# A change to a kernel

A Trainium2 kernel in Tile. Each change is traced through the code before it is run; then its result is given, and at the end why.

## The kernel

This version passes the check below. Parts that the changes do not touch are left out, as marked.

~~~python
import math
from collections import deque
from contextlib import ExitStack
import concourse.bass as bass
import concourse.tile as tile
from concourse import mybir
from concourse._compat import with_exitstack
F32 = mybir.dt.float32
BF = mybir.dt.bfloat16
I32 = mybir.dt.int32
U16 = mybir.dt.uint16
U32 = mybir.dt.uint32
AF = mybir.ActivationFunctionType
OP = mybir.AluOpType
AX = mybir.AxisListType
DVE = mybir.EngineType.DVE
PSUM = bass.MemoryType.PSUM
DRAM = bass.MemoryType.DRAM
P = 128
D = 256
HEADS = 4
HD = 32
NE = 8
EPS = 1e-5
SLOPE = 0.01
G = 4
RING = 16
W = D + 1
AHEAD = 8
MSGS = 32
STOP = object()
@with_exitstack
def gps_kernel(ctx: ExitStack, tc: tile.TileContext, x, src, dst, wlr, bl, wq, wk, wv,
               w_out, b_out, rw, w1, b1, w2, b2, out):
    nc = tc.nc
    N = x.shape[0]
    E = src.shape[0]
    NB = (N + P - 1) // P
    tail = N - (NB - 1) * P
    EP = max(p for p in range(1, P + 1) if E % p == 0)
    EC = E // EP
    NCH = max(c for c in range(1, 6) if EC % c == 0)
    CW = EC // NCH
    NS = (E + NB * (P - 1)) // P
    groups = [(b, min(G, NB - b)) for b in range(0, NB, G)]
    falling = [(max(NB - r - G, 0), min(G, NB - r)) for r in range(0, NB, G)]
    NG = len(groups)
    NC = (NS + P - 1) // P
    FAR = 1 << 21
    def ends_by(r):
        p = 1 - math.sqrt((NB - r) * P / (NB * P)) if r < NB else 1.0
        spread = math.sqrt(E * p * (1 - p)) / P
        return int(E * p / P + r / 2 + 4.5 * math.hypot(spread, math.sqrt(r / 12)) + 2)
    due = [min(ends_by(min(r + G, NB)), NS) for r in range(0, NB, G)]
    consts = ctx.enter_context(tc.tile_pool(name="consts", bufs=1))
    dram = ctx.enter_context(tc.tile_pool(name="dram", bufs=1, space=DRAM))
    edges = dram.tile([E + P, 2], I32, name="edges")
    y_tab = [dram.tile([NB * P, D], F32, name=f"y{i}") for i in range(3)]
    z_tab = [dram.tile([NB * P, D], F32, name=f"z{i}") for i in range(3)]
    q_tab = dram.tile([P, NB * P], F32, name="q_tab")
    def rows(t, b, n):
        return t[b * P:(b + n) * P, :].rearrange("(j p) d -> p j d", p=P)
    def load_x(t, b, n):
        if b + n < NB or tail == P:
            nc.sync.dma_start(t[:, :n, :], rows(x, b, n))
            return
        nc.vector.memset(t, 0.0)
        if n > 1:
            nc.sync.dma_start(t[:, :n - 1, :], rows(x, b, n - 1))
        nc.sync.dma_start(t[:tail, n - 1, :], x[N - tail:N, :])
    def spread(t):
        return bass.AP(tensor=t.tensor, offset=t.offset,
                       ap=[[0, P], [D, t.shape[0]], [1, D]])
    diff = consts.tile([P, P], I32, name="diff")
    nc.gpsimd.iota(diff, pattern=[[1, P]], base=0, channel_multiplier=-1)
    ident = consts.tile([P, P], F32, name="ident")
    nc.vector.tensor_scalar(ident, diff, 0.0, None, op0=OP.is_equal)
    cols = consts.tile([P, P], F32, name="cols")
    nc.gpsimd.iota(cols, pattern=[[1, P]], base=0, channel_multiplier=0,
                   allow_small_or_imprecise_dtypes=True)
    ones = consts.tile([P, P], F32, name="ones")
    nc.vector.memset(ones, 1.0)
    due_sb = consts.tile([1, NG], F32, name="due_sb")
    for g in range(NG):
        nc.gpsimd.memset(due_sb[:, g:g + 1], float(due[g]))
    eps = consts.tile([P, 1], F32, name="eps")
    nc.vector.memset(eps, EPS)
    bl_sb = consts.tile([P, 3, D], F32, name="bl_sb")
    bo_sb = consts.tile([P, 1, D], F32, name="bo_sb")
    cw_sb = consts.tile([P, D], F32, name="cw_sb")
    slot_stack = ctx.enter_context(ExitStack())
    slotp = slot_stack.enter_context(tc.tile_pool(name="slotp", bufs=1, side="right"))
    where = slotp.tile([1, NS], I32, name="where")
    other = slotp.tile([1, 1], I32, name="other")
    src_of = slotp.tile([P, NC * P], I32, name="src_of")
    dst_of = slotp.tile([P, NC * P], F32, name="dst_of")
    def layer_norm(pool, o, t, n):
        st = pool.tile([P, G, nc.vector.BN_STATS_DIM], F32, name="st")
        mv = pool.tile([P, G, nc.vector.BN_AGGR_DIM], F32, name="mv")
        for j in range(n):
            nc.vector.bn_stats(st[:, j, :], t[:, j, :])
            nc.vector.bn_aggr(mv[:, j, :], st[:, j, :])
        rs = pool.tile([P, G], F32, name="rs")
        nc.scalar.activation(rs[:, :n], mv[:, :n, 1], AF.Sqrt, bias=eps)
        nc.vector.reciprocal(rs[:, :n], rs[:, :n])
        for j in range(n):
            nc.vector.tensor_scalar(o[:, j, :], t[:, j, :], mv[:, j, 0:1], rs[:, j:j + 1],
                                    op0=OP.subtract, op1=OP.mult)
    def linear(psum, bufs, pool, layer, w, hT, b, n):
        for j in range(n):
            if j % 2 == 0:
                yz = pool.tile([P, 2, 2 * D], F32, name="yz")
            p = psum.tile([P, 2 * D], F32, name="p_mm", tag="p_mm", bufs=bufs)
            for k in range(2):
                nc.tensor.matmul(p, hT[:, k, j * P:(j + 1) * P], w[:, k, :],
                                 start=(k == 0), stop=(k == 1))
            nc.scalar.copy(yz[:, j % 2, :D], p[:, :D])
            nc.vector.tensor_add(yz[:, j % 2, D:], p[:, D:], bl_sb[:, layer, :])
            if j % 2 == 1 or j == n - 1:
                m = j % 2 + 1
                nc.sync.dma_start(rows(y_tab[layer], b + j + 1 - m, m), yz[:, :m, :D])
                nc.sync.dma_start(rows(z_tab[layer], b + j + 1 - m, m), yz[:, :m, D:])
            yield
    with ExitStack() as first:
        keep = first.enter_context(tc.tile_pool(name="keep", bufs=1))
        sort = first.enter_context(tc.tile_pool(name="sort", bufs=1))
        work = first.enter_context(tc.tile_pool(name="work", bufs=2))
        psum = first.enter_context(tc.tile_pool(name="psum1", bufs=1, space=PSUM))
        blk = sort.tile([EP, EC], BF, name="blk")
        val = sort.tile([EP, EC, 2], I32, name="val")
        def blocks_of(o, t, lo):
            nc.vector.tensor_scalar(lo, t, P - 1, None, op0=OP.bitwise_and)
            nc.vector.tensor_scalar(t, t, 7, None, op0=OP.logical_shift_right)
            nc.vector.tensor_scalar(o, t, float(NB), None, op0=OP.min)
            nc.vector.scalar_tensor_tensor(t, o, float(P), lo, op0=OP.mult, op1=OP.add)
        for c in range(NCH):
            s = slice(c * CW, (c + 1) * CW)
            dst_i = work.tile([EP, CW], I32, name="dst_i", tag="t0")
            nc.sync.dma_start(dst_i, dst.rearrange("(p c) -> p c", p=EP)[:, s])
            src_i = work.tile([EP, CW], I32, name="src_i", tag="t1")
            nc.scalar.dma_start(src_i, src.rearrange("(p c) -> p c", p=EP)[:, s])
            lo = work.tile([EP, CW], I32, name="lo", tag="t2", bufs=1)
# ... lines 143 to 145 left out
        fill = sort.tile([P, 2], I32, name="fill")
# ... lines 147 to 151 left out
        nxt_i = sort.tile([EP, 1], I32, name="nxt_i")
        nc.vector.memset(nxt_i, FAR)
        nc.sync.dma_start(nxt_i[:EP - 1], dst.rearrange("(p c) -> p c", p=EP)[1:, 0:1])
        nxt = sort.tile([EP, 1], BF, name="nxt")
        nxt_lo = sort.tile([EP, 1], I32, name="nxt_lo")
        blocks_of(nxt, nxt_i, nxt_lo)
        falls = sort.tile([EP, NCH + 1], F32, name="falls")
        for c in range(NCH):
            s = slice(c * CW, min((c + 1) * CW, EC - 1))
            less = work.tile([EP, CW], BF, name="less", tag="eq")
# ... lines 162 to 165 left out
        fall = sort.tile([EP, 1], F32, name="fall")
        nc.vector.tensor_reduce(fall, falls, AX.X, OP.max)
        p_fall = psum.tile([1, 1], F32, name="p_fall", tag="p_sm")
        nc.tensor.matmul(p_fall, fall, ones[:EP, 0:1], start=True, stop=True)
        fall_i = sort.tile([1, 1], I32, name="fall_i")
# ... lines 171 to 173 left out
        def place_all():
            n_of = sort.tile([EP, NCH, NB + 1], F32, name="n_of")
            for c in range(NCH):
                for b in range(NB + 1):
                    eq = work.tile([EP, CW], BF, name="eq0", tag="eq")
# ... lines 179 to 181 left out
            n_all = sort.tile([EP, NB + 1], F32, name="n_all")
# ... lines 183 to 186 left out
            upper = sort.tile([P, P], F32, name="upper")
            nc.vector.tensor_scalar(upper, diff, 0.0, None, op0=OP.is_gt)
            p_tot = psum.tile([P, NB + 1], F32, name="p_tot", tag="p_sm")
            nc.tensor.matmul(p_tot, ones[:EP, :], n_all, start=True, stop=True)
            ends = sort.tile([EP, NB + 1], F32, name="ends_e")
            nc.vector.tensor_tensor_scan(ends, ones[:EP, :NB + 1], p_tot[:EP], 0.0,
                                         op0=OP.mult, op1=OP.add)
            base = [sort.tile([EP, NB + 1], F32, name=f"base{c}") for c in range(NCH)]
            nc.vector.tensor_sub(base[0], ends, p_tot[:EP])
            nc.vector.tensor_scalar(base[0], base[0], -1.0, None, op0=OP.add)
            p_ear = psum.tile([P, NB + 1], F32, name="p_ear", tag="p_sm")
# ... lines 198 to 201 left out
            ones_w = sort.tile([EP, CW], U16, name="ones_w")
            nc.vector.memset(ones_w, 1)
            for c in range(NCH):
                s = slice(c * CW, (c + 1) * CW)
                pos = work.tile([EP, CW], F32, name="pos", tag="t0")
                nc.vector.memset(pos, 0.0)
                for b in range(NB + 1):
                    eq = work.tile([EP, CW], U16, name="eq", tag="eq")
                    nc.vector.tensor_scalar(eq, blk[:, s], float(b), None, op0=OP.is_equal)
                    run = work.tile([EP, CW], F32, name="run", tag="t1")
# ... lines 212 to 214 left out
                at = work.tile([EP, CW], I32, name="at", tag="t2", bufs=1)
# ... lines 216 to 228 left out
        NK = (E + P - 1) // P
        first_of = sort.tile([P, 1], F32, name="first_of")
        nc.gpsimd.iota(first_of, pattern=[[0, 1]], base=0, channel_multiplier=P,
                       allow_small_or_imprecise_dtypes=True)
        first_r = sort.tile([P, NB + 1], F32, name="first_r")
        nc.gpsimd.iota(first_r, pattern=[[P, NB + 1]], base=0, channel_multiplier=0,
                       allow_small_or_imprecise_dtypes=True)
        KC = (NK + P - 1) // P
        samp_i = sort.tile([P, KC], I32, name="samp_i")
# ... lines 238 to 243 left out
        samp = sort.tile([P, KC], F32, name="samp")
        nc.vector.tensor_copy(samp, samp_i)
        p_lt = psum.tile([P, 1], F32, name="p_lt", tag="p_sm")
        for c in range(KC):
            past = work.tile([P, NB + 1], F32, name="past_s", tag="past_c")
# ... lines 249 to 251 left out
        row0 = sort.tile([NB + 1, 1], F32, name="row0")
        nc.vector.tensor_scalar(row0, p_lt[:NB + 1], -1.0, 0.0, op0=OP.add, op1=OP.max)
        nc.vector.tensor_scalar(row0, row0, float(P), None, op0=OP.mult)
        row_i = sort.tile([NB + 1, 1], I32, name="row_i")
        nc.vector.tensor_copy(row_i, row0)
        near = sort.tile([NB + 1, P, 2], I32, name="near")
# ... lines 258 to 260 left out
        start_c = sort.tile([P, 1], F32, name="start_c")
        nc.vector.memset(start_c, 0.0)
        near_lt = sort.tile([NB + 1, P], F32, name="near_lt")
# ... lines 264 to 266 left out
        turn_i = sort.tile([P, NB + 1], I32, name="turn_i")
        nc.gpsimd.iota(turn_i, pattern=[[1, NB + 1]], base=-NB, channel_multiplier=1)
        turn = sort.tile([P, NB + 1], F32, name="turn")
        nc.vector.tensor_scalar(turn, turn_i, 0.0, None, op0=OP.is_equal)
        p_st = psum.tile([P, NB + 1], F32, name="p_st", tag="p_sm")
        nc.tensor.matmul(p_st, start_c.to_broadcast([P, P]), turn, start=True, stop=True)
        starts = sort.tile([P, NB + 1], F32, name="starts")
        nc.vector.tensor_copy(starts, p_st)
        n_i = sort.tile([P, NB], I32, name="n_i")
# ... lines 276 to 278 left out
        slots = sort.tile([P, NB], F32, name="slots")
        nc.vector.tensor_copy(slots, n_i)
        ends = sort.tile([P, NB], F32, name="ends")
        nc.vector.tensor_tensor_scan(ends, ones[:, :NB], slots, 0.0, op0=OP.mult, op1=OP.add)
        shift = sort.tile([P, NB], F32, name="shift")
# ... lines 284 to 286 left out
        step = sort.tile([P, NB], F32, name="step")
        nc.vector.memset(step[:, NB - 1:], float(FAR))
        nc.vector.tensor_sub(step[:, :NB - 1], shift[:, 1:], shift[:, :NB - 1])
        p_en = psum.tile([P, P], F32, name="p_en", tag="p_sm")
        nc.tensor.transpose(p_en[:NB, :], ends, ident)
        end_c = sort.tile([NB, 1], F32, name="end_c")
        nc.vector.tensor_copy(end_c, p_en[:NB, 0:1])
        for s0 in range(0, NS, 512):
            n = min(512, NS - s0)
            nums = work.tile([NB, 512], F32, name="nums", bufs=1)
            nc.gpsimd.iota(nums, pattern=[[1, 512]], base=s0, channel_multiplier=0,
                           allow_small_or_imprecise_dtypes=True)
            past = work.tile([NB, 512], F32, name="past", bufs=1)
            nc.vector.tensor_scalar(past, nums, end_c, None, op0=OP.is_ge)
            p_blk = psum.tile([1, 512], F32, name="p_blk", tag="p_sm")
# ... lines 302 to 304 left out
        late = sort.tile([1, 2 * NG], F32, name="late")
# ... lines 306 to 314 left out
        any_late = sort.tile([1, 1], F32, name="any_late")
        nc.vector.tensor_reduce(any_late, late, AX.X, OP.max)
        nc.vector.tensor_copy(other, any_late)
        slot_no = sort.tile([P, NC], F32, name="slot_no")
        nc.gpsimd.iota(slot_no, pattern=[[P, NC]], base=0, channel_multiplier=1,
                       allow_small_or_imprecise_dtypes=True)
        for c in range(NC):
            past = work.tile([P, NB], F32, name="past_c")
            nc.vector.tensor_scalar(past, ends, slot_no[:, c:c + 1], None, op0=OP.is_le)
            of = work.tile([P, 2], F32, name="of")
# ... lines 325 to 331 left out
            of_i = work.tile([P, 1], I32, name="of_i")
# ... lines 333 to 335 left out
            got = work.tile([P, P, 2], I32, name="got")
# ... lines 337 to 339 left out
            got_f = work.tile([P, 2, P], F32, name="got_f")
# ... lines 341 to 343 left out
            for t, to in ((0, src_of), (1, dst_of)):
                p_t = psum.tile([P, P], F32, name="p_t", tag="p_mm", bufs=5)
                nc.tensor.transpose(p_t, got_f[:, t, :], ident)
                nc.vector.tensor_copy(to[:, c * P:(c + 1) * P], p_t)
        wlr0 = keep.tile([P, 2, 2 * D], F32, name="wlr0")
        nc.scalar.dma_start(wlr0, wlr[:, 0])
        wq_sb = keep.tile([P, 2, HEADS * HD], F32, name="wq_sb")
        nc.scalar.dma_start(wq_sb, wq)
        wkv_sb = keep.tile([P, 2, 2, HEADS * HD], F32, name="wkv_sb")
        nc.scalar.dma_start(wkv_sb[:, :, 0, :], wk)
        nc.scalar.dma_start(wkv_sb[:, :, 1, :], wv)
        wo_sb = keep.tile([P, D], F32, name="wo_sb")
        nc.scalar.dma_start(wo_sb, w_out)
        key = keep.tile([P, NB, P], F32, name="key")
        value = keep.tile([P, NB, P + 1], F32, name="value")
        nc.vector.memset(value[:, :, P:], 1.0)
        tops = keep.tile([P, NG], F32, name="tops")
        for g, (b, n) in enumerate(groups):
            valid = min(N - b * P, n * P)
            xt = work.tile([P, G, D], F32, name="xt")
            load_x(xt, b, n)
            layer_norm(work, xt, xt, n)
            p_tr = psum.tile([P, 2, G * P], F32, name="p_tr", tag="p_tr")
# ... lines 367 to 370 left out
            xT = work.tile([P, 2, G * P], F32, name="xT")
            nc.scalar.copy(xT[:, :, :n * P], p_tr[:, :, :n * P])
            p_k = psum.tile([P, 2 * D], F32, name="p_k", tag="p_mm", bufs=5)
# ... lines 374 to 377 left out
            p_q = psum.tile([P, 2 * D], F32, name="p_q", tag="p_mm", bufs=5)
# ... lines 379 to 381 left out
            qT = work.tile([P, G * P], F32, name="qT")
            nc.scalar.activation(qT[:, :n * P], p_q[:, :n * P], AF.Copy, scale=HD ** -0.5)
            nc.scalar.dma_start(q_tab[:, b * P:(b + n) * P], qT[:, :n * P])
            for j in range(n):
                p_kv = psum.tile([P, 2, P], F32, name="p_kv", tag="p_mm", bufs=5)
# ... lines 387 to 393 left out
        top = keep.tile([P, 1], F32, name="top")
        nc.vector.reduce_max(top, tops, axis=AX.X)
        p_top = psum.tile([P, P], F32, name="p_top", tag="p_sm")
        nc.tensor.transpose(p_top, top.to_broadcast([P, P]), ident)
        top_r = keep.tile([P, 1, P], F32, name="top_r")
        nc.vector.tensor_copy(top_r[:, 0, :], p_top)
        p_ctx = psum.tile([P, P + 1], F32, name="p_ctx", tag="p_sm")
# ... lines 401 to 410 left out
        rsum = keep.tile([P, 1], F32, name="rsum")
        nc.vector.reciprocal(rsum, p_ctx[:, P:])
        ctx_bd = keep.tile([P, P], F32, name="ctx_bd")
# ... lines 414 to 417 left out
        p_ct = psum.tile([P, P], F32, name="p_ct", tag="p_sm")
        nc.tensor.transpose(p_ct, ctx_bd, ident)
        ctx_t = keep.tile([P, P], F32, name="ctx_t")
        nc.vector.tensor_copy(ctx_t, p_ct)
        p_cw = psum.tile([P, D], F32, name="p_cw", tag="p_sm")
        nc.tensor.matmul(p_cw, ctx_t, wo_sb, start=True, stop=True)
        nc.vector.tensor_copy(cw_sb, p_cw)
    def slot(layer, s, at, to_of, msgs, work, psum):
        w = W if layer == 0 else D
        msg = msgs[s % len(msgs)]
        nc.gpsimd.indirect_dma_start(
            out=msg[:, :D], out_offset=None, in_=y_tab[layer],
            in_offset=bass.IndirectOffsetOnAxis(ap=src_of[:, s:s + 1], axis=0))
        hot = work.tile([P, P], F32, name="hot", bufs=4)
        nc.vector.tensor_scalar(hot, cols, dst_of[:, s:s + 1], None, op0=OP.is_equal)
        p = psum.tile([P, W], F32, name="p_agg", bufs=2)
        nc.tensor.matmul(p[:, :w], hot, msg[:, :w], start=True, stop=True)
        to = to_of[:, bass.ds(at, w)]
        nc.vector.tensor_add(to, to, p[:, :w])
    def addresses(s, n, held):
        _, at = nc.values_load_multi_w_load_instructions(
            where[0:1, s:min(s + AHEAD, n)], engines=[DVE], min_val=0,
            max_val=(held - 1) * W, skip_runtime_bounds_check_because="clamped above")
        return at
    def finish(layer, b, n, sums, inv, work):
        r0 = NB - b - n
        if layer == 0:
            nc.vector.tensor_scalar(inv[:, r0:r0 + n], sums[:, :n, D], 1.0, None, op0=OP.max)
            nc.vector.reciprocal(inv[:, r0:r0 + n], inv[:, r0:r0 + n])
        h = work.tile([P, G, D], F32, name="h")
        nc.sync.dma_start(h[:, :n, :], rows(z_tab[layer], b, n))
        for j in range(n):
            i = n - 1 - j
            nc.vector.scalar_tensor_tensor(h[:, j, :], sums[:, i, :D],
                                           inv[:, r0 + i:r0 + i + 1], h[:, j, :],
                                           op0=OP.mult, op1=OP.add)
        nc.vector.memset(sums if layer == 0 else sums[:, :n, :D], 0.0)
        if layer == 2:
            nc.sync.dma_start(rows(z_tab[2], b, n), h[:, :n, :])
            return None
        nc.vector.scalar_tensor_tensor(h[:, :n, :], h[:, :n, :], SLOPE, h[:, :n, :],
                                       op0=OP.mult, op1=OP.max)
        return h
    def products(layer, b, n, h, wlr12, work, psum):
        hT = work.tile([P, 2, G * P], F32, name="hT")
        for k in range(2):
            p_tr = psum.tile([P, G * P], F32, name="p_tr2", tag="p_tr", bufs=1)
            for j in range(n):
                nc.tensor.transpose(p_tr[:, j * P:(j + 1) * P], h[:, j, k * P:(k + 1) * P], ident)
            nc.scalar.copy(hT[:, k, :n * P], p_tr[:, :n * P])
            yield
        yield from linear(psum, 2, work, layer + 1, wlr12[:, layer], hT, b, n)
    def softmaxed(b, n, e):
        work, psum = e.work, e.psum
        xt = work.tile([P, G, D], F32, name="x3")
        load_x(xt, b, n)
        o = work.tile([P, G, D], F32, name="o3")
        nc.sync.dma_start(o[:, :n, :], rows(z_tab[2], b, n))
        qT = work.tile([P, G * P], F32, name="q3")
        nc.sync.dma_start(qT[:, :n * P], q_tab[:, b * P:(b + n) * P])
        yield
        nc.vector.tensor_add(xt[:, :n, :], xt[:, :n, :], bo_sb.to_broadcast([P, n, D]))
        low = work.tile([P, G], F32, name="low")
        nc.vector.tensor_reduce(low[:, :n], o[:, :n, :], AX.X, OP.max, negate=True)
        tot = work.tile([P, G], F32, name="tot")
        for j in range(n):
            ex = work.tile([P, D], F32, name="ex", bufs=1)
# ... lines 485 to 487 left out
        yield
        nc.vector.tensor_sub(low[:, :n], low[:, :n], tot[:, :n])
        for j in range(n):
            p_mix = psum.tile([P, D], F32, name="p_mix", tag="p_sm")
            nc.tensor.matmul(p_mix, qT[:, j * P:(j + 1) * P], cw_sb, start=True, stop=True)
            nc.vector.scalar_tensor_tensor(o[:, j, :], o[:, j, :], low[:, j:j + 1], p_mix,
                                           op0=OP.add, op1=OP.add)
        nc.vector.tensor_add(xt[:, :n, :], xt[:, :n, :], o[:, :n, :])
        yield
        layer_norm(work, o, xt, n)
        yield
        tT = work.tile([P, 2, G * P], F32, name="tT")
        for k in range(2):
            p_tr = psum.tile([P, G * P], F32, name="p_tr3", tag="p_tr", bufs=1)
# ... lines 502 to 504 left out
        nc.vector.tensor_add(xt[:, :n, :], xt[:, :n, :], o[:, :n, :])
        yield
        p_r = psum.tile([P, G, NE], F32, name="p_r", tag="p_sm")
# ... lines 508 to 511 left out
        lg = work.tile([P, G, NE], F32, name="lg")
        nc.vector.tensor_copy(lg[:, :n], p_r[:, :n])
        mx = work.tile([P, G, 1], F32, name="mx")
# ... lines 515 to 517 left out
        yield
        v8 = work.tile([P, G, NE], F32, name="v8")
        i8 = work.tile([P, G, NE], U32, name="i8")
# ... lines 521 to 523 left out
        i8f = work.tile([P, G, NE], F32, name="i8f")
        nc.vector.tensor_copy(i8f[:, :n], i8[:, :n])
        den = work.tile([P, G, 1], F32, name="den")
# ... lines 527 to 529 left out
        comb = work.tile([P, G, NE], F32, name="comb")
        pick = work.tile([P, G, NE], F32, name="pick")
# ... lines 532 to 538 left out
        yield
        p_c = psum.tile([G * NE, P], F32, name="p_c", tag="p_sm")
        nc.tensor.transpose(p_c[:n * NE], comb[:, :n].rearrange("p j e -> p (j e)"), ident)
        combT = work.tile([G * NE, P], F32, name="combT")
        nc.vector.tensor_copy(combT[:n * NE], p_c[:n * NE])
        for j in range(n):
            p_b = psum.tile([P, D], F32, name="p_b", tag="p_sm")
            nc.tensor.matmul(p_b, combT[:n * NE], e.b2[:n * NE, j, :], start=True, stop=True)
            nc.vector.tensor_add(xt[:, j, :], xt[:, j, :], p_b)
        e.made[b] = xt, tT, comb
    def experts(b, n, e):
        work, psum = e.work, e.psum
        xt, tT, comb = e.made.pop(b)
        for i in range(NE):
            hT = work.tile([P, 2, G * P], F32, name="hT3")
            for m in range(2):
                p_h = psum.tile([P, G * P], F32, name="p_h", tag="p_mm", bufs=2)
                for k in range(2):
                    nc.tensor.matmul(p_h[:, :n * P], e.w1[:, i, k, m * P:(m + 1) * P],
                                     tT[:, k, :n * P], start=(k == 0), stop=(k == 1))
                nc.scalar.activation(hT[:, m, :n * P], p_h[:, :n * P], AF.Gelu,
                                     bias=e.b1[:, i, m:m + 1])
                yield
            for j in range(n):
                p_y = psum.tile([P, D], F32, name="p_y", bufs=2)
                for m in range(2):
                    nc.tensor.matmul(p_y, hT[:, m, j * P:(j + 1) * P], e.w2[:, i, m, :],
                                     start=(m == 0), stop=(m == 1))
                nc.vector.scalar_tensor_tensor(xt[:, j, :], p_y, comb[:, j, i:i + 1], xt[:, j, :],
                                               op0=OP.mult, op1=OP.add)
                if j % 2 == 1 or j == n - 1:
                    yield
        if b + n < NB or tail == P:
            nc.sync.dma_start(rows(out, b, n), xt[:, :n, :])
        else:
            if n > 1:
                nc.sync.dma_start(rows(out, b, n - 1), xt[:, :n - 1, :])
            nc.sync.dma_start(out[N - tail:N, :], xt[:tail, n - 1, :])
    class Experts:
        def __init__(self, big, work, psum):
            self.work, self.psum, self.made = work, psum, {}
            self.w1 = big.tile([P, NE, 2, D], F32, name="w1_sb")
            self.w2 = big.tile([P, NE, 2, D], F32, name="w2_sb")
            self.rw = big.tile([P, 2, NE], F32, name="rw_sb")
            nc.scalar.dma_start(self.rw, rw)
            self.b1 = big.tile([P, NE, 2], F32, name="b1_sb")
            nc.scalar.dma_start(self.b1, b1)
            self.b2 = big.tile([G * NE, G, D], F32, name="b2_sb")
            nc.vector.memset(self.b2, 0.0)
            for j in range(G):
                nc.scalar.dma_start(self.b2[j * NE:(j + 1) * NE, j, :], b2)
            for e in range(NE):
                nc.scalar.dma_start(self.w1[:, e], w1[:, e])
                nc.scalar.dma_start(self.w2[:, e], w2[:, e])
    def open_pool(stack, name, **kw):
        return stack.enter_context(tc.tile_pool(name=name, **{"bufs": 1, **kw}))
    def take_messages(lists, n):
        msgs = [lists.tile([P, W], F32, name=f"msg{i}") for i in range(n)]
        for msg in msgs:
            nc.vector.memset(msg[:, D:], 1.0)
        return msgs
    def one_by_one():
        with ExitStack() as stack:
            aggp = open_pool(stack, "agg")
            agg = aggp.tile([P, NB * W], F32, name="agg")
            aggv = agg.rearrange("p (b w) -> p b w", w=W)
            inv = aggp.tile([P, NB], F32, name="inv")
            nc.vector.memset(agg, 0.0)
            nc.vector.tensor_scalar(where, where, float(W), None, op0=OP.mult)
            with ExitStack() as inner:
                lists = open_pool(inner, "lists")
                work = open_pool(inner, "work2", bufs=2)
                psum = open_pool(inner, "psum2", space=PSUM)
                wlr12 = lists.tile([P, 2, 2, 2 * D], F32, name="wlr12")
                nc.sync.dma_start(wlr12, wlr[:, 1:])
                msgs = take_messages(lists, 8)
                for layer in range(3):
                    for s in range(NS):
                        if s % AHEAD == 0:
                            at = addresses(s, NS, NB)
                        slot(layer, s, at[s % AHEAD], agg, msgs, work, psum)
                    for b, n in falling:
                        r0 = NB - b - n
                        h = finish(layer, b, n, aggv[:, r0:r0 + n], inv, work)
                        if layer < 2:
                            for _ in products(layer, b, n, h, wlr12, work, psum):
                                pass
            with ExitStack() as inner:
                e = Experts(open_pool(inner, "big"), open_pool(inner, "work3", bufs=2),
                            open_pool(inner, "psum3", space=PSUM))
                for b, n in falling:
                    for _ in softmaxed(b, n, e):
                        pass
                    for _ in experts(b, n, e):
                        pass
    def on_the_way():
        with ExitStack() as stack:
            lists = open_pool(stack, "lists_w")
            work = open_pool(stack, "work_w", bufs=2)
            psum = open_pool(stack, "psum_w", space=PSUM)
            ring = lists.tile([P, RING * W], F32, name="ring")
            rings = ring.rearrange("p (b w) -> p b w", w=W)
            inv = lists.tile([P, NB], F32, name="inv_w")
            nc.vector.memset(ring, 0.0)
            nc.vector.tensor_scalar(where, where, RING - 1, None, op0=OP.bitwise_and)
            nc.vector.tensor_scalar(where, where, float(W), None, op0=OP.mult)
            wlr12 = lists.tile([P, 2, 2, 2 * D], F32, name="wlr12_w")
            nc.sync.dma_start(wlr12, wlr[:, 1:])
            msgs = take_messages(lists, MSGS)
            e = Experts(lists, work, psum)
            for layer in range(3):
                heads, tails, credit = deque(), deque(), 0.0
                def advance():
                    if layer < 2:
                        if heads and next(heads[0], STOP) is STOP:
                            heads.popleft()
                        return
                    if tails and next(tails[0], STOP) is STOP:
                        tails.popleft()
                    if heads and len(tails) < 2:
                        if next(heads[0][0], STOP) is STOP:
                            tails.append(experts(*heads.popleft()[1], e))
                g = 0
                for s in range(due[-1]):
                    if s % AHEAD == 0:
                        at = addresses(s, due[-1], RING)
                    slot(layer, s, at[s % AHEAD], ring, msgs, work, psum)
                    while g < NG and due[g] == s + 1:
                        b, n = falling[g]
                        i = (g * G) % RING
                        h = finish(layer, b, n, rings[:, i:i + n], inv, work)
                        heads.append(products(layer, b, n, h, wlr12, work, psum) if layer < 2
                                     else (softmaxed(b, n, e), (b, n)))
                        g += 1
                    advance()
                while heads or tails:
                    advance()
# ... lines 676 to 680 left out
    slot_stack.close()
def arrange(i):
    import numpy as np
    a = {k: np.asarray(v) for k, v in i.items()}
    def halves(w):
        return np.ascontiguousarray(np.swapaxes(w.reshape(2, P, *w.shape[1:]), 0, 1))
    gnn = [[a[f"L0_gnn_{t}{n}"] for t in ("Wl", "bl", "Wr")] for n in range(3)]
# ... lines 688 to 707 left out
def kernel(**inputs):
    import concourse.bacc as bacc
    from concourse.bass_utils import run_bass_kernel_spmd
    arrays = arrange(inputs)
    nc = bacc.Bacc("TRN2", target_bir_lowering=False, num_devices=1)
    args = [nc.dram_tensor(f"in_{k}", v.shape, mybir.dt.from_np(v.dtype), kind="ExternalInput").ap()
            for k, v in arrays.items()]
    out = nc.dram_tensor("out", arrays["x"].shape, F32, kind="ExternalOutput").ap()
    with tile.TileContext(nc) as tc:
        gps_kernel(tc, *args, out)
    r = run_bass_kernel_spmd(nc, [{f"in_{k}": v for k, v in arrays.items()}], core_ids=[0])
    return r.results[0]["out"]
~~~

## The check

Each version is built for the chip and then run in the instruction-level simulator with its race detector on. The run must end, and the outputs must be finite and agree with the reference within bounds. A version can fail by a data race, a semaphore race, a deadlock, NaN or inf, wrong values, a read of memory that it has not written, or a refusal by the build. The simulator fills memory that was never written with NaN and refuses most reads of bytes that still belong to an earlier tile. Tile gives a tile its slot at its first write; tiles of one tag take their slots in the order in which the code first writes them, while other ready work may be reordered; a deadlock over slots is found when the kernel is built.

## Change 1, to the kernel above

~~~diff
--- before.py
+++ after.py
@@ -28,7 +28,7 @@
 W = D + 1
 AHEAD = 8
 MSGS = 32
-STOP = object()
+SHARE = (1.2, 1.2, 1.05)
 @with_exitstack
 def gps_kernel(ctx: ExitStack, tc: tile.TileContext, x, src, dst, wlr, bl, wq, wk, wv,
                w_out, b_out, rw, w1, b1, w2, b2, out):
@@ -107,6 +107,14 @@
             nc.vector.tensor_scalar(o[:, j, :], t[:, j, :], mv[:, j, 0:1], rs[:, j:j + 1],
                                     op0=OP.subtract, op1=OP.mult)
     def linear(psum, bufs, pool, layer, w, hT, b, n):
+        yz, late = None, None
+        def evict(j, yz, p):
+            nc.scalar.copy(yz[:, j % 2, :D], p[:, :D])
+            nc.vector.tensor_add(yz[:, j % 2, D:], p[:, D:], bl_sb[:, layer, :])
+            if j % 2 == 1 or j == n - 1:
+                m = j % 2 + 1
+                nc.sync.dma_start(rows(y_tab[layer], b + j + 1 - m, m), yz[:, :m, :D])
+                nc.sync.dma_start(rows(z_tab[layer], b + j + 1 - m, m), yz[:, :m, D:])
         for j in range(n):
             if j % 2 == 0:
                 yz = pool.tile([P, 2, 2 * D], F32, name="yz")
@@ -114,13 +122,12 @@
             for k in range(2):
                 nc.tensor.matmul(p, hT[:, k, j * P:(j + 1) * P], w[:, k, :],
                                  start=(k == 0), stop=(k == 1))
-            nc.scalar.copy(yz[:, j % 2, :D], p[:, :D])
-            nc.vector.tensor_add(yz[:, j % 2, D:], p[:, D:], bl_sb[:, layer, :])
-            if j % 2 == 1 or j == n - 1:
-                m = j % 2 + 1
-                nc.sync.dma_start(rows(y_tab[layer], b + j + 1 - m, m), yz[:, :m, :D])
-                nc.sync.dma_start(rows(z_tab[layer], b + j + 1 - m, m), yz[:, :m, D:])
-            yield
+            if late:
+                evict(*late)
+            late = j, yz, p
+            yield 1.75
+        evict(*late)
+        yield 0.0
     with ExitStack() as first:
         keep = first.enter_context(tc.tile_pool(name="keep", bufs=1))
         sort = first.enter_context(tc.tile_pool(name="sort", bufs=1))
@@ -439,13 +446,11 @@
             where[0:1, s:min(s + AHEAD, n)], engines=[DVE], min_val=0,
             max_val=(held - 1) * W, skip_runtime_bounds_check_because="clamped above")
         return at
-    def finish(layer, b, n, sums, inv, work):
+    def finish(layer, b, n, sums, inv, work, h):
         r0 = NB - b - n
         if layer == 0:
             nc.vector.tensor_scalar(inv[:, r0:r0 + n], sums[:, :n, D], 1.0, None, op0=OP.max)
             nc.vector.reciprocal(inv[:, r0:r0 + n], inv[:, r0:r0 + n])
-        h = work.tile([P, G, D], F32, name="h")
-        nc.sync.dma_start(h[:, :n, :], rows(z_tab[layer], b, n))
         for j in range(n):
             i = n - 1 - j
             nc.vector.scalar_tensor_tensor(h[:, j, :], sums[:, i, :D],
@@ -465,7 +470,7 @@
             for j in range(n):
                 nc.tensor.transpose(p_tr[:, j * P:(j + 1) * P], h[:, j, k * P:(k + 1) * P], ident)
             nc.scalar.copy(hT[:, k, :n * P], p_tr[:, :n * P])
-            yield
+            yield 0.9
         yield from linear(psum, 2, work, layer + 1, wlr12[:, layer], hT, b, n)
     def softmaxed(b, n, e):
         work, psum = e.work, e.psum
@@ -475,8 +480,10 @@
         nc.sync.dma_start(o[:, :n, :], rows(z_tab[2], b, n))
         qT = work.tile([P, G * P], F32, name="q3")
         nc.sync.dma_start(qT[:, :n * P], q_tab[:, b * P:(b + n) * P])
-        yield
+        yield 0.0
+        yield 0.0
         nc.vector.tensor_add(xt[:, :n, :], xt[:, :n, :], bo_sb.to_broadcast([P, n, D]))
+        yield 0.0
         low = work.tile([P, G], F32, name="low")
         nc.vector.tensor_reduce(low[:, :n], o[:, :n, :], AX.X, OP.max, negate=True)
         tot = work.tile([P, G], F32, name="tot")
@@ -485,48 +492,69 @@
             nc.scalar.activation(ex, o[:, j, :], AF.Exp, bias=low[:, j:j + 1],
                                  accum_out=tot[:, j:j + 1])
         nc.scalar.activation(tot[:, :n], tot[:, :n], AF.Ln)
-        yield
-        nc.vector.tensor_sub(low[:, :n], low[:, :n], tot[:, :n])
+        p_mix = None
+        for j in range(n + 1):
+            if j:
+                if j == 1:
+                    yield 0.0
+                    nc.vector.tensor_sub(low[:, :n], low[:, :n], tot[:, :n])
+                i = j - 1
+                nc.vector.scalar_tensor_tensor(o[:, i, :], o[:, i, :], low[:, i:i + 1], p_mix,
+                                               op0=OP.add, op1=OP.add)
+            if j < n:
+                p_mix = psum.tile([P, D], F32, name="p_mix", tag="p_sm")
+                nc.tensor.matmul(p_mix, qT[:, j * P:(j + 1) * P], cw_sb, start=True, stop=True)
+                yield 0.45
+        nc.vector.tensor_add(xt[:, :n, :], xt[:, :n, :], o[:, :n, :])
+        yield 0.0
+        st = work.tile([P, G, nc.vector.BN_STATS_DIM], F32, name="st")
+        mv = work.tile([P, G, nc.vector.BN_AGGR_DIM], F32, name="mv")
         for j in range(n):
-            p_mix = psum.tile([P, D], F32, name="p_mix", tag="p_sm")
-            nc.tensor.matmul(p_mix, qT[:, j * P:(j + 1) * P], cw_sb, start=True, stop=True)
-            nc.vector.scalar_tensor_tensor(o[:, j, :], o[:, j, :], low[:, j:j + 1], p_mix,
-                                           op0=OP.add, op1=OP.add)
-        nc.vector.tensor_add(xt[:, :n, :], xt[:, :n, :], o[:, :n, :])
-        yield
-        layer_norm(work, o, xt, n)
-        yield
+            nc.vector.bn_stats(st[:, j, :], xt[:, j, :])
+            nc.vector.bn_aggr(mv[:, j, :], st[:, j, :])
+        rs = work.tile([P, G], F32, name="rs")
+        nc.scalar.activation(rs[:, :n], mv[:, :n, 1], AF.Sqrt, bias=eps)
+        yield 0.0
+        nc.vector.reciprocal(rs[:, :n], rs[:, :n])
+        for j in range(n):
+            nc.vector.tensor_scalar(o[:, j, :], xt[:, j, :], mv[:, j, 0:1], rs[:, j:j + 1],
+                                    op0=OP.subtract, op1=OP.mult)
+        yield 0.0
         tT = work.tile([P, 2, G * P], F32, name="tT")
         for k in range(2):
             p_tr = psum.tile([P, G * P], F32, name="p_tr3", tag="p_tr", bufs=1)
             for j in range(n):
                 nc.tensor.transpose(p_tr[:, j * P:(j + 1) * P], o[:, j, k * P:(k + 1) * P], ident)
             nc.scalar.copy(tT[:, k, :n * P], p_tr[:, :n * P])
+            yield 0.9
         nc.vector.tensor_add(xt[:, :n, :], xt[:, :n, :], o[:, :n, :])
-        yield
+        yield 0.0
         p_r = psum.tile([P, G, NE], F32, name="p_r", tag="p_sm")
         for j in range(n):
             for k in range(2):
                 nc.tensor.matmul(p_r[:, j, :], tT[:, k, j * P:(j + 1) * P], e.rw[:, k, :],
                                  start=(k == 0), stop=(k == 1))
+        yield 2.0
         lg = work.tile([P, G, NE], F32, name="lg")
         nc.vector.tensor_copy(lg[:, :n], p_r[:, :n])
         mx = work.tile([P, G, 1], F32, name="mx")
         nc.vector.tensor_reduce(mx[:, :n, 0], lg[:, :n], AX.X, OP.max)
         nc.vector.tensor_sub(lg[:, :n], lg[:, :n], mx[:, :n].to_broadcast([P, n, NE]))
         nc.scalar.activation(lg[:, :n], lg[:, :n], AF.Exp)
-        yield
+        yield 0.0
         v8 = work.tile([P, G, NE], F32, name="v8")
         i8 = work.tile([P, G, NE], U32, name="i8")
         for j in range(n):
             nc.vector.max(v8[:, j, :], lg[:, j, :])
             nc.vector.max_index(i8[:, j, :], v8[:, j, :], lg[:, j, :])
+        yield 0.0
         i8f = work.tile([P, G, NE], F32, name="i8f")
         nc.vector.tensor_copy(i8f[:, :n], i8[:, :n])
         den = work.tile([P, G, 1], F32, name="den")
         nc.vector.tensor_add(den[:, :n], v8[:, :n, 0:1], v8[:, :n, 1:2])
         nc.vector.reciprocal(den[:, :n], den[:, :n])
         nc.vector.tensor_mul(v8[:, :n, 0:2], v8[:, :n, 0:2], den[:, :n].to_broadcast([P, n, 2]))
+        yield 0.0
         comb = work.tile([P, G, NE], F32, name="comb")
         pick = work.tile([P, G, NE], F32, name="pick")
         nums = cols[:, :NE].rearrange("p (o e) -> p o e", o=1)
@@ -536,47 +564,108 @@
             nc.vector.tensor_mul(t[:, :n], t[:, :n],
                                  v8[:, :n, i:i + 1].to_broadcast([P, n, NE]))
         nc.vector.tensor_add(comb[:, :n], comb[:, :n], pick[:, :n])
-        yield
         p_c = psum.tile([G * NE, P], F32, name="p_c", tag="p_sm")
         nc.tensor.transpose(p_c[:n * NE], comb[:, :n].rearrange("p j e -> p (j e)"), ident)
+        yield 0.3
         combT = work.tile([G * NE, P], F32, name="combT")
         nc.vector.tensor_copy(combT[:n * NE], p_c[:n * NE])
-        for j in range(n):
-            p_b = psum.tile([P, D], F32, name="p_b", tag="p_sm")
-            nc.tensor.matmul(p_b, combT[:n * NE], e.b2[:n * NE, j, :], start=True, stop=True)
-            nc.vector.tensor_add(xt[:, j, :], xt[:, j, :], p_b)
-        e.made[b] = xt, tT, comb
-    def experts(b, n, e):
-        work, psum = e.work, e.psum
-        xt, tT, comb = e.made.pop(b)
-        for i in range(NE):
-            hT = work.tile([P, 2, G * P], F32, name="hT3")
-            for m in range(2):
-                p_h = psum.tile([P, G * P], F32, name="p_h", tag="p_mm", bufs=2)
-                for k in range(2):
-                    nc.tensor.matmul(p_h[:, :n * P], e.w1[:, i, k, m * P:(m + 1) * P],
-                                     tT[:, k, :n * P], start=(k == 0), stop=(k == 1))
-                nc.scalar.activation(hT[:, m, :n * P], p_h[:, :n * P], AF.Gelu,
-                                     bias=e.b1[:, i, m:m + 1])
-                yield
-            for j in range(n):
-                p_y = psum.tile([P, D], F32, name="p_y", bufs=2)
-                for m in range(2):
-                    nc.tensor.matmul(p_y, hT[:, m, j * P:(j + 1) * P], e.w2[:, i, m, :],
-                                     start=(m == 0), stop=(m == 1))
-                nc.vector.scalar_tensor_tensor(xt[:, j, :], p_y, comb[:, j, i:i + 1], xt[:, j, :],
-                                               op0=OP.mult, op1=OP.add)
-                if j % 2 == 1 or j == n - 1:
-                    yield
+        p_b = None
+        for j in range(n + 1):
+            if j:
+                nc.vector.tensor_add(xt[:, j - 1, :], xt[:, j - 1, :], p_b)
+            if j < n:
+                p_b = psum.tile([P, D], F32, name="p_b", tag="p_sm")
+                nc.tensor.matmul(p_b, combT[:n * NE], e.b2[:n * NE, j, :], start=True, stop=True)
+                yield 0.45
+        e.made.append((b, n, xt, tT, comb))
+        yield 0.0
+    def store(b, n, xt):
         if b + n < NB or tail == P:
             nc.sync.dma_start(rows(out, b, n), xt[:, :n, :])
         else:
             if n > 1:
                 nc.sync.dma_start(rows(out, b, n - 1), xt[:, :n - 1, :])
             nc.sync.dma_start(out[N - tail:N, :], xt[:tail, n - 1, :])
+    def expert_steps(e):
+        work, psum = e.work, e.psum
+        before, late, head, stored = [], [], None, None
+        def go_on():
+            nonlocal head
+            if head is None and e.ready and not e.made and not stored:
+                head = softmaxed(*e.ready.popleft(), e)
+            if head is None:
+                return -1.0
+            cost = next(head, None)
+            if cost is None:
+                head = None
+                return 0.0
+            return cost
+        def weigh():
+            while late:
+                p, xt, comb, i, j0, m = late.pop(0)
+                for j in range(j0, j0 + m):
+                    nc.vector.scalar_tensor_tensor(xt[:, j, :], p[:, j - j0, :], comb[:, j, i:i + 1],
+                                                   xt[:, j, :], op0=OP.mult, op1=OP.add)
+        def outer(half):
+            cost = 0.0
+            if before:
+                hT, b, n, xt, comb, i = before[0]
+                j0, m = 2 * half, min(2, n - 2 * half)
+                if m > 0:
+                    p = psum.tile([P, 2, D], F32, name="p_y", bufs=2)
+                    for j in range(j0, j0 + m):
+                        for k in range(2):
+                            nc.tensor.matmul(p[:, j - j0, :], hT[:, k, j * P:(j + 1) * P],
+                                             e.w2[:, i, k, :], start=(k == 0), stop=(k == 1))
+                    late.append((p, xt, comb, i, j0, m))
+                    cost = 0.9 * m
+                if half == 1:
+                    before.pop(0)
+            return cost
+        while True:
+            while not e.made:
+                cost = go_on()
+                if cost >= 0:
+                    yield cost
+                    continue
+                if before:
+                    for half in range(2):
+                        cost = outer(half)
+                        yield cost
+                        weigh()
+                    store(*stored)
+                    stored = None
+                elif e.last:
+                    return
+                else:
+                    yield -1.0
+            b, n, xt, tT, comb = e.made.popleft()
+            for i in range(NE):
+                hT = work.tile([P, 2, G * P], F32, name="hT3")
+                for m in range(2):
+                    p_h = psum.tile([P, G * P], F32, name="p_h", tag="p_mm", bufs=2)
+                    for k in range(2):
+                        nc.tensor.matmul(p_h[:, :n * P], e.w1[:, i, k, m * P:(m + 1) * P],
+                                         tT[:, k, :n * P], start=(k == 0), stop=(k == 1))
+                    nc.scalar.activation(hT[:, m, :n * P], p_h[:, :n * P], AF.Gelu,
+                                         bias=e.b1[:, i, m:m + 1])
+                    yield 0.43 * n
+                    weigh()
+                    cost = outer(m)
+                    yield cost
+                    weigh()
+                    if i == 0 and m == 1 and stored:
+                        store(*stored)
+                        stored = None
+                    cost = go_on()
+                    if cost > 0:
+                        yield cost
+                before.append((hT, b, n, xt, comb, i))
+            stored = b, n, xt
     class Experts:
         def __init__(self, big, work, psum):
-            self.work, self.psum, self.made = work, psum, {}
+            self.work, self.psum = work, psum
+            self.ready, self.made, self.last = deque(), deque(), False
             self.w1 = big.tile([P, NE, 2, D], F32, name="w1_sb")
             self.w2 = big.tile([P, NE, 2, D], F32, name="w2_sb")
             self.rw = big.tile([P, 2, NE], F32, name="rw_sb")
@@ -619,18 +708,19 @@
                         slot(layer, s, at[s % AHEAD], agg, msgs, work, psum)
                     for b, n in falling:
                         r0 = NB - b - n
-                        h = finish(layer, b, n, aggv[:, r0:r0 + n], inv, work)
+                        h = work.tile([P, G, D], F32, name="h")
+                        nc.sync.dma_start(h[:, :n, :], rows(z_tab[layer], b, n))
+                        finish(layer, b, n, aggv[:, r0:r0 + n], inv, work, h)
                         if layer < 2:
                             for _ in products(layer, b, n, h, wlr12, work, psum):
                                 pass
             with ExitStack() as inner:
                 e = Experts(open_pool(inner, "big"), open_pool(inner, "work3", bufs=2),
                             open_pool(inner, "psum3", space=PSUM))
-                for b, n in falling:
-                    for _ in softmaxed(b, n, e):
-                        pass
-                    for _ in experts(b, n, e):
-                        pass
+                e.ready.extend(falling)
+                e.last = True
+                for _ in expert_steps(e):
+                    pass
     def on_the_way():
         with ExitStack() as stack:
             lists = open_pool(stack, "lists_w")
@@ -646,33 +736,69 @@
             nc.sync.dma_start(wlr12, wlr[:, 1:])
             msgs = take_messages(lists, MSGS)
             e = Experts(lists, work, psum)
+            stack.enter_context(tc.manual_schedule())
+            last = due[-1]
             for layer in range(3):
-                heads, tails, credit = deque(), deque(), 0.0
-                def advance():
+                w = W if layer == 0 else D
+                hots, sums, zs, jobs = {}, {}, {}, deque()
+                at = ()
+                def make_hot(s):
+                    hot = work.tile([P, P], F32, name="hot", bufs=6)
+                    nc.vector.tensor_scalar(hot, cols, dst_of[:, s:s + 1], None, op0=OP.is_equal)
+                    hots[s] = hot
+                def add(s):
+                    nonlocal at
+                    if s % AHEAD == 0:
+                        at = addresses(s, last, RING)
+                    to = ring[:, bass.ds(at[s % AHEAD], w)]
+                    nc.vector.tensor_add(to, to, sums.pop(s)[:, :w])
+                def complete(g):
+                    b, n = falling[g]
+                    i = (g * G) % RING
+                    h = finish(layer, b, n, rings[:, i:i + n], inv, work, zs.pop(g))
                     if layer < 2:
-                        if heads and next(heads[0], STOP) is STOP:
-                            heads.popleft()
-                        return
-                    if tails and next(tails[0], STOP) is STOP:
-                        tails.popleft()
-                    if heads and len(tails) < 2:
-                        if next(heads[0][0], STOP) is STOP:
-                            tails.append(experts(*heads.popleft()[1], e))
-                g = 0
-                for s in range(due[-1]):
-                    if s % AHEAD == 0:
-                        at = addresses(s, due[-1], RING)
-                    slot(layer, s, at[s % AHEAD], ring, msgs, work, psum)
-                    while g < NG and due[g] == s + 1:
-                        b, n = falling[g]
-                        i = (g * G) % RING
-                        h = finish(layer, b, n, rings[:, i:i + n], inv, work)
-                        heads.append(products(layer, b, n, h, wlr12, work, psum) if layer < 2
-                                     else (softmaxed(b, n, e), (b, n)))
+                        jobs.append(products(layer, b, n, h, wlr12, work, psum))
+                    else:
+                        e.ready.append((b, n))
+                if layer == 2:
+                    jobs.append(expert_steps(e))
+                credit, g = 0.0, 0
+                for s in range(2):
+                    make_hot(s)
+                for s in range(last + 2):
+                    if s < last:
+                        nc.gpsimd.indirect_dma_start(
+                            out=msgs[s % MSGS][:, :D], out_offset=None, in_=y_tab[layer],
+                            in_offset=bass.IndirectOffsetOnAxis(ap=src_of[:, s:s + 1], axis=0))
+                        if s + 2 < last:
+                            make_hot(s + 2)
+                        p = psum.tile([P, W], F32, name="p_agg", bufs=2)
+                        nc.tensor.matmul(p[:, :w], hots.pop(s), msgs[s % MSGS][:, :w],
+                                         start=True, stop=True)
+                        sums[s] = p
+                    if 1 <= s <= last:
+                        add(s - 1)
+                    for i, d in enumerate(due):
+                        if d - 12 == s or (s == 0 and d < 12):
+                            b, n = falling[i]
+                            zs[i] = work.tile([P, G, D], F32, name="h", bufs=3)
+                            nc.sync.dma_start(zs[i][:, :n, :], rows(z_tab[layer], b, n))
+                    while g < NG and due[g] + 1 == s:
+                        complete(g)
                         g += 1
-                    advance()
-                while heads or tails:
-                    advance()
+                    credit = min(credit + SHARE[layer], 4.0)
+                    while jobs and credit > 0:
+                        cost = next(jobs[0], None)
+                        if cost is None:
+                            jobs.popleft()
+                        elif cost < 0:
+                            break
+                        else:
+                            credit -= max(cost, 0.35)
+                e.last = layer == 2
+                while jobs:
+                    if next(jobs[0], None) is None:
+                        jobs.popleft()
     with tc.If(nc.values_load(other[0:1, 0:1], min_val=0, max_val=1,
                               skip_runtime_bounds_check_because="a flag") > 0) as chosen:
         one_by_one()
~~~

### Trace

1. Hunks in order.
 - `STOP` becomes `SHARE`, three credit rates.
 - `linear` delays each eviction by one trip through `late`; tags `p_mm`, `yz`; it yields costs.
 - `finish` receives `h` instead of allocating and loading it.
 - `products` yields 0.9.
 - `softmaxed` is cut into finer steps: tags `p_sm`, `p_tr`, tiles `st`, `mv`, `rs` inlined.
 - `experts` becomes `store` plus `expert_steps`; `p_y` grows to `[P, 2, D]`; outer products run one expert late.
 - `Experts` gains `ready` and `last`, and `made` becomes a deque.
 - `one_by_one` allocates `h` and drives `expert_steps`.
 - `on_the_way` enters `tc.manual_schedule()`, uses `hot` bufs 6, `h` bufs 3, adds one slot late, and prefetches `h`.

2. `linear`. Can `p_mm` with 2 buffers jam? Trip j=0 writes p0. Trip 1 writes p1, then `evict(*late)` reads p0. Trip 2 writes p2 in p0's slot, whose readers are already emitted, then evicts p1. After the loop the last p is evicted. `yz` is carried in the tuple, so evict(1) writes the first `yz` although trip 2 has made the second. Trip 3 evicts j=2 into the second. With n=1 the closing `evict` handles j=0. The inner `late` is local and does not touch the tile of that name. The caller in the first phase is in the left-out lines; any loop over the generator works.

3. Aggregation, `p_agg` bufs 2. s=0 writes p(0); s=1 writes p(1), then `add(0)`; s=2 reuses p(0)'s slot after its reader was emitted. At s=last no matmul is issued and `add(last-1)` runs; at s=last+1 the test `due[g] + 1 == s` completes the last group. Every sum is popped once. `hots`: 0 and 1 are made beforehand, s+2 at s, so three are alive of six. `at` is reloaded when the added slot is a multiple of 8, before use, and `nonlocal at` binds the variable of `on_the_way`.

4. Is `finish` now too late for the ring? `complete(g)` runs at s=due[g]+1, after `add(due[g])`, one slot further than before, when slot due[g]-1 was the last added. Trouble needs slot due[g] to belong to blocks 16 further on, so that it lands in the group's ring columns. `due` lies only about 4.5 deviations above the group's expected end, and the next user of those columns starts three groups later. The guard on `other` is partly left out, so the exact equality is not excluded by a printed line; it would need three whole groups inside the margin. A small doubt on values remains.

5. `h` prefetch under a code-order schedule: can a fourth `h` be asked for before the first is released? It is loaded at s=due-12, and used until the transposes of `products` (layers 0, 1) or `finish` (layer 2). A fourth load at due[g+3]-12 must follow the transposes of group g, at roughly due[g]+1 to +3 without backlog. A group's products cost 2*0.9 + 4*1.75 = 8.8 credits (plus a 0.35 floor step), about 8 trips at 1.2. So spacings above about 8 slots keep the queue short, and 3*8-12=12 trips leave room. For example, NB=32 and 65536 edges give due of about 40 and 79, a spacing near 39. N and E are not printed, so a very sparse graph could deadlock here; nothing shown says it is one. Prefetch also precedes use: `d < 12` is caught at s=0, d=12 by the first clause, so `zs.pop(g)` always finds a written tile.

6. Do prefetches read unwritten `z_tab`? `z_tab[layer+1]` is written by `linear`; `while jobs` drains every generator before the next layer. Tile tracks the DRAM write before the DMA read and supplies the semaphore, which matters since the Trainium skill's DMA page says two DMAs on one queue are not ordered without it. In layer 2, `finish` writes `z_tab[2]` before `e.ready.append`, and `softmaxed` reads after that.

7. `softmaxed` and the single `p_sm` bank. In the p_mix loop trip j first emits the read of the former `p_mix`, then allocates the next. `low` minus `tot` is done at j==1, before its first use. `p_r` is copied before `p_c` is written; `p_c` is copied before p_b(0); each p_b is added before the next. Only one `head` exists, so no second softmax stands between. `p_tr` is copied in each k before the next write; products of earlier layers are finished. `rs`: Sqrt, then reciprocal, then use, in dependency order. The left-out exponential lines are unchanged.

8. `expert_steps`, tile lifetimes. Group A, i=0: `hT` gets both m halves, `before` is empty, then it is appended. i=1: a second `hT3`; `outer(0)` and `outer(1)` read the former and pop it. i=2 takes the first slot, all of whose readers are emitted. p_y: `late` gets one tile, and `weigh()` follows right after the yield; two buffers suffice. n=1 or 2: half 1 has m<=0, no tile, and pops.
 At i=7 of A the last outer product remains and `stored` is set. With B in `made`, B's i=0 runs `outer(0)`, `outer(1)` and weighs into A's `xt`, then `store` runs at m==1. Without B, the `while not e.made` branch does both halves, stores and clears. Thus all 8 experts enter before the output DMA.

9. `x3`, `tT`, `comb` with 2 buffers: could a third softmax start too early? `go_on` requires `not e.made and not stored`. While B is in `made` none starts; once B is popped, `stored` (A) blocks until A's store is emitted. So C's `x3` follows all accesses of A. A head already running while `stored` is set is B itself, the second slot. Closed.

10. Ends. In layer 2 a cost of -1 breaks the inner loop; `e.last` turns true before the drain, `go_on` empties `ready`, and `return` ends it. In `one_by_one` `last` is set first, and all of `falling` is consumed. `STOP` has no printed user left, as every old `advance` went.

11. PSUM in `psum_w`: p_agg 2, p_tr 1, p_mm 2, p_y 2 (2*256*4 = 2048 bytes, one bank), p_sm 1: eight banks. Two accumulation groups share a p_y bank: the second `start` clears bits across the bank, but the first group is already stopped, and the Trainium skill's PSUM page says only bits, not data, are cleared. DVE reads after both. SBUF grows by one `h` (4096 bytes) and two `hot` (1024 bytes); the main buffers come to about 170 KiB plus slot lists whose size is not printed, so no total near the limit can be formed.

12. Code-order schedule: each slot reuse checked comes after its former readers in the code, so in-order queues have no backward wait. How the builder treats `manual_schedule` is not shown here. No operand is new in kind: GpSimd touches only SBUF and DRAM, and PSUM readers are DVE and ACT with one PSUM input.

13. Weighing: no certain fault was found. The riskiest new access is the `h` prefetch with three buffers; it is closed by `d - 12 == s` against the due spacing for any graph of ordinary density. After it come the one-slot-late `finish` and the space growth. The forecast is that the version passes.

Verdict before the run: it passes the check (chance of passing: 78 in 100).

### Result

The version passed the check. It also gave the right result on a Trainium2 chip.

## Why change 1 passed

A near version produced NaN or inf:

~~~text
output 0 (12500, 256): relative error nan (under 2e-2 is asked for); farthest at (0, 0): nan for -9.732139587402344; 3200000 of 3200000 elements are not finite
~~~

From that version to this one:

~~~diff
--- before.py
+++ after.py
@@ -721,5 +721,4 @@
                 e.last = True
                 for _ in expert_steps(e):
-                    print("STEP", _, len(e.made), len(e.ready))
                     pass
     def on_the_way():
@@ -796,6 +795,6 @@
                             break
                         else:
-                            credit -= cost
-                e.last = True
+                            credit -= max(cost, 0.35)
+                e.last = layer == 2
                 while jobs:
                     if next(jobs[0], None) is None:
~~~

One `Experts` object serves all three layers of `on_the_way`: `e = Experts(lists, work, psum)` stands before `for layer in range(3)`. `expert_steps(e)` starts with `made`, `ready` and `before` empty, and then chooses between `elif e.last: return` and `yield -1.0`. It must choose the yield until `complete` has filled `e.ready`. `e.last = layer == 2` keeps the flag false through layers 0 and 1 and through layer 2's slot loop. It turns true only before the final `while jobs` drain, when every group has been appended.

The near version wrote `e.last = True` at the end of layer 0. In layer 2 the first `next(jobs[0], None)` then finds nothing ready, `go_on` gives -1.0, the generator returns and is popped. No `softmaxed` or `store` runs, so `out` is never written. The message fits exactly: 12500 × 256 = 3200000, and all 3200000 elements are not finite. The run of `on_the_way` is inferred from this, because `one_by_one` makes its own `Experts`. The rule comes from Python generator behaviour in the code, and from the stated NaN fill.

The other differing charge, `max(cost, 0.35)`, stops zero-cost steps from being free. It alters only pacing, and no run isolates it.

The trace in hindsight. Step 10 touched the deciding place: "`e.last` turns true before the drain" is right. It did not say that the same object lives through layers 0 and 1, so an unconditional assignment would end the generator at once. Step 13 ranked the `h` prefetch as riskiest instead, so the central risk was closed only in passing.

Step 5's spacing rests on a guessed graph. Step 4 leans on the partly left-out `other` guard, step 2 on the left-out first-phase caller of `linear`, and step 12 on unknown `manual_schedule` behaviour. The pass settles all of these for this input in the checker, and the chip run gave the right result too. Sparser graphs are not run. Recounted: eight PSUM banks, and 8.8 credits for a group of four.

To carry over. When a kernel's work is moved into a Python generator that returns on an end flag of an object shared by several layers, trace that flag from the first layer on and check that it is still false when the generator is first advanced with its queue empty.
